# Second layer's one-hot pipeline: an earlier start for each bucket's loop buffers on the Vector engine, with a sixth column in the bucket table

A Trainium2 kernel in raw Bass, reviewed for correctness before it was run.

## The reference

~~~python
import numpy as np
import jax
import jax.numpy as jnp
def _softmax(x, axis=-1):
    return jax.nn.softmax(x, axis=axis)
def _gelu(x):
    return jax.nn.gelu(x, approximate=True)
def _silu(x):
    return jax.nn.silu(x)
def _sigmoid(x):
    return jax.nn.sigmoid(x)
def _layernorm(x, axis=-1, eps=1e-05):
    m = jnp.mean(x, axis=axis, keepdims=True)
    v = jnp.var(x, axis=axis, keepdims=True)
    return (x - m) / jnp.sqrt(v + eps)
def _scatter_add(tgt, idx, src, axis=0):
    return tgt.at[idx].add(src)
def _segment_sum(src, seg, n):
    return jax.ops.segment_sum(src, seg, n)
kernel_name = 'mk_gnn_resnorm_d2_gnn_r8_345a8e'
def setup_inputs(seed: int=0):
    np.random.seed(seed)
    _w = jnp.asarray
    def _rec_inputs():
        import jax
        import jax.numpy as jnp
        _gk = jax.random.key(seed)
        x = -0.0002117 + 1 * jax.random.normal(jax.random.fold_in(_gk, 1), (12500, 256), jnp.float32)
        _s = jax.random.randint(jax.random.fold_in(_gk, 2), (100000,), 0, 12500, jnp.int32)
        _d = jax.random.randint(jax.random.fold_in(_gk, 3), (100000,), 0, 12500, jnp.int32)
        _loop = jnp.arange(12500, dtype=jnp.int32)
        src = jnp.concatenate([_s, _d, _loop])
        dst = jnp.concatenate([_d, _s, _loop])
        _o = jnp.argsort(dst, stable=True)
        src = src[_o]
        dst = dst[_o]
        edge_attr_16 = 0.000196303 + 1.00016 * jax.random.normal(jax.random.fold_in(_gk, 12), (212500, 16), jnp.float32)
        edge_weight = jax.random.uniform(jax.random.fold_in(_gk, 14), (212500,), jnp.float32, 0.0, 0.03125)
        return (x, src, dst, edge_attr_16, edge_weight)
    x, src, dst, edge_attr_16, edge_weight = _rec_inputs()
    def _L0_gnn_setup():
        import jax, jax.numpy as jnp
        import numpy as np
        N = 12500
        E = 200000
        D = 256
        EDGE_DIM = 16
        BN_EPS = 1e-05
        key = jax.random.key(seed)
        k = jax.random.split(key, 8)
        s = 1.0 / np.sqrt(D).astype(np.float32)
        return {'h': jax.random.normal(k[0], (N, D), jnp.float32), 'edge_index': jax.random.randint(k[1], (2, E), 0, N, dtype=jnp.int64), 'edge_attr': jax.random.normal(k[2], (E, EDGE_DIM), jnp.float32), 'W1': jax.random.normal(k[3], (D, D), jnp.float32) * s, 'b1': jnp.zeros((D,), jnp.float32), 'W2': jax.random.normal(k[4], (D, D), jnp.float32) * s, 'b2': jnp.zeros((D,), jnp.float32), 'gamma': jnp.ones((D,), jnp.float32), 'beta': jnp.zeros((D,), jnp.float32), 'eps_gin': jnp.zeros((), jnp.float32)}
    _L0_gnn_all = _L0_gnn_setup()
    _L0_gnn_in = {k: v for k, v in _L0_gnn_all.items() if k in ('W1', 'b1', 'W2', 'b2', 'gamma', 'beta', 'eps_gin')}
    del _L0_gnn_all
    def _L1_gnn_setup():
        import jax, jax.numpy as jnp
        import numpy as np
        N_NODES = 12500
        N_EDGES = 400000
        D_IN = 256
        D_OUT = 256
        key = jax.random.key(seed)
        k1, k2, k3, k4, k5 = jax.random.split(key, 5)
        x = jax.random.normal(k1, (N_NODES, D_IN), dtype=jnp.float32)
        edge_row = jax.random.randint(k2, (N_EDGES,), 0, N_NODES, dtype=jnp.int32)
        edge_col = jax.random.randint(k3, (N_EDGES,), 0, N_NODES, dtype=jnp.int32)
        edge_val = jax.random.uniform(k4, (N_EDGES,), dtype=jnp.float32) / 32.0
        bound = 1.0 / np.sqrt(D_IN)
        weight = jax.random.uniform(k5, (D_IN, D_OUT), minval=-bound, maxval=bound, dtype=jnp.float32)
        return {'x': x, 'edge_row': edge_row, 'edge_col': edge_col, 'edge_val': edge_val, 'weight': weight}
    _L1_gnn_all = _L1_gnn_setup()
    _L1_gnn_in = {k: v for k, v in _L1_gnn_all.items() if k in ('weight',)}
    del _L1_gnn_all
    return {'x': x, 'src': src, 'dst': dst, 'edge_attr_16': edge_attr_16, 'edge_weight': edge_weight, 'L0_gnn_W1': _L0_gnn_in['W1'], 'L0_gnn_b1': _L0_gnn_in['b1'], 'L0_gnn_W2': _L0_gnn_in['W2'], 'L0_gnn_b2': _L0_gnn_in['b2'], 'L0_gnn_gamma': _L0_gnn_in['gamma'], 'L0_gnn_beta': _L0_gnn_in['beta'], 'L0_gnn_eps_gin': _L0_gnn_in['eps_gin'], 'L1_gnn_weight': _L1_gnn_in['weight']}
def reference(x, src, dst, edge_attr_16, edge_weight, L0_gnn_W1, L0_gnn_b1, L0_gnn_W2, L0_gnn_b2, L0_gnn_gamma, L0_gnn_beta, L0_gnn_eps_gin, L1_gnn_weight):
    import jax
    import jax.numpy as jnp
    def _L0_gnn_ref(h, edge_index, edge_attr, W1, b1, W2, b2, gamma, beta, eps_gin):
        import jax, jax.numpy as jnp
        import numpy as np
        N = 12500
        E = 200000
        D = 256
        EDGE_DIM = 16
        BN_EPS = 1e-05
        src, dst = (edge_index[0], edge_index[1])
        agg = jax.ops.segment_sum(h[src], dst, num_segments=N)
        z = (1.0 + eps_gin) * h + agg
        z = jax.nn.relu(z @ W1 + b1) @ W2 + b2
        mean = jnp.mean(z, axis=0)
        var = jnp.var(z, axis=0)
        z = (z - mean) * jax.lax.rsqrt(var + BN_EPS) * gamma + beta
        return z + h
    def _L1_gnn_ref(x, edge_row, edge_col, edge_val, weight):
        import jax, jax.numpy as jnp
        import numpy as np
        N_NODES = 12500
        N_EDGES = 400000
        D_IN = 256
        D_OUT = 256
        gathered = edge_val[:, None] * x[edge_col]
        support = jax.ops.segment_sum(gathered, edge_row, num_segments=N_NODES)
        out = jax.nn.relu(support @ weight)
        return out
    edge_index = jnp.stack([src, dst])
    x = _layernorm(x + _L0_gnn_ref(x, edge_index, edge_attr_16, L0_gnn_W1, L0_gnn_b1, L0_gnn_W2, L0_gnn_b2, L0_gnn_gamma, L0_gnn_beta, L0_gnn_eps_gin), axis=-1)
    x = _layernorm(x + _L1_gnn_ref(x, src, dst, edge_weight, L1_gnn_weight), axis=-1)
    return x
_drawn_inputs = setup_inputs
def setup_inputs(seed=0):
    import zlib
    import numpy as np
    out = dict(_drawn_inputs(seed))
    spreads = {'L0_gnn_b1': (0.0, 0.8),
     'L0_gnn_b2': (0.0, 0.8),
     'L0_gnn_gamma': (1.0, 0.2),
     'L0_gnn_beta': (0.0, 0.1)}
    factors = {'edge_weight': 4.042}
    for name, (base, spread) in spreads.items():
        noise = np.random.default_rng([zlib.crc32(name.encode()), seed]).standard_normal(out[name].shape)
        drawn = base * np.exp(spread * noise) if base else spread * noise
        out[name] = jnp.asarray(drawn.astype(out[name].dtype))
    for name, factor in factors.items():
        out[name] = (out[name] * factor).astype(out[name].dtype)
    return out
~~~

## The kernel before

This version passed the check below.

Parts that the change does not touch are left out, as marked.

~~~python
from contextlib import ExitStack
import numpy as np
import concourse.bass as bass
from concourse import mybir
P = 128
D = 256
KH = D // P
WIDE = D + 16
PAIR = 2 * P
RING = 32
HALF = RING // 2
AHEAD = HALF // 2
TWO = 2
GROUP = 4
XBUFS = 8
BW = 2
SUPER = 18
COLS = 2 * SUPER
THIRDS = 3
SPAN = COLS // THIRDS
PARTS = 6
HEADS = 4
WIDTH = COLS // PARTS
BATCH = 8
ALONE = 2 * TWO + BATCH
SLOTS = 64
BIG = 1 << 20
IN_RANGE = "the table's entries are clamped to the pairs of a sweep when they are computed"
IN_RANGE2 = "the buckets' chunks are counted from the edges, and all edges fill no more than these pairs"
NORM_EPS = 1e-5
# ... lines 31 to 39 left out
def gnn(nc, x, src, dst, edge_weight, w1, b1, w2, b2, gamma, beta, eps_gin, w3, lists, stage_dram, z_dram, x1_dram, out):
    f32, i32, bf16 = mybir.dt.float32, mybir.dt.int32, mybir.dt.bfloat16
    ALU = mybir.AluOpType
    ACT = mybir.ActivationFunctionType
    AX = mybir.AxisListType
    ds = bass.ds
    N, E = x.shape[0], src.shape[0]
    NT = -(-N // P)
    LAST = N - (NT - 1) * P
    NP, ROUNDS, PADP, NB = edge_sizes(E)
    ROWS = NB * P
    NBK, SPARE, ENTRIES = list_sizes(N, E)
    NB1 = NBK + 1
    NS = -(-NP // SUPER)
    FORE = NS // 2
    CHUNKS = E // P + 2 * NBK
    BLOCKS = -(-(-(-CHUNKS // (2 * RING)) * (2 * RING)) // P)
    BUCKET = BW * P
    assert NT == NBK * BW and NS * SUPER <= ROWS and NBK + COLS * P // SLOTS <= P and 2 * NS + 4 == NT and (-(-CHUNKS // (2 * RING)) + 1) * RING <= ROWS + RING
    assert RING == 32 and BATCH == 8 and NT % 2 == 0 and GROUP * XBUFS <= RING
    TURNS = 3 * 2 * -(-NB // 4)
    NG = -(-NT // GROUP)
    DUOS = NT // 2
    WORK = COLS * NBK // 2 + COLS * NBK // 4 + 2 * PARTS * WIDTH * P
    ZEROS = ENTRIES // (P * P)
    LG = NT - (NG - 1) * GROUP
    assert NG % 2 == 1 and NG > XBUFS
    ctx = ExitStack()
    with ctx:
        def sb(name, shape, dt):
            return ctx.enter_context(nc.sbuf_tensor(name, shape, dt))
        def sem(name):
            return ctx.enter_context(nc.semaphore(name))
# ... lines 73 to 77 left out
        ring_self = ring_rows[:, :, :, D]
        srcT = sb("srcT", [P, ROWS + RING, 2], i32)
        dstT = sb("dstT", [P, ROWS, 2], f32)
        wT = sb("wT", [P, ROWS, 2], f32)
# ... lines 82 to 94 left out
        col_f = sb("col_f", [P, SPAN, SPAN], f32)
        bucket_i = sb("bucket_i", [P, COLS], i32)
        local_i = sb("local_i", [P, COLS], i32)
        pad = sb("pad", [P, COLS], f32)
        bucket_f = sb("bucket_f", [P, COLS], f32)
        row_total = sb("row_total", [P, THIRDS, NB1], bf16)
        within = sb("within", [P, COLS], f32)
        key = sb("key", [P, COLS], f32)
        runs_i = sb("runs_i", [P, NB1], i32)
        runs_to = sb("runs_to", [P, NB1], f32)
        run_at = sb("run_at", [P, NB1], f32)
        first_slot = sb("first_slot", [P, NB1], f32)
        many = sb("many", [P, NB1], f32)
        place_f = sb("place_f", [P, COLS], f32)
        place_i = sb("place_i", [P, COLS], i32)
        parts_i = sb("parts_i", [P, 2, COLS], i32)
        current = sb("current", [P, 2, COLS], f32)
        tile_nodes = sb("tile_nodes", [P, 2, P], f32)
        tile_step = sb("tile_step", [P, 1], f32)
        ranks_f = sb("ranks_f", [P, THIRDS + 1, NB1], f32)
        slot_is = sb("slot_is", [P, 2, WIDTH, SLOTS], f32)
        filled = sb("filled", [P, NB1], f32)
        shifted = sb("shifted", [P, NB1 + 1], f32)
        jump = sb("jump", [P, NB1], f32)
        chosen = sb("chosen", [P, NB1], f32)
        taken = sb("taken", [P, NB1], f32)
        target_f = sb("target_f", [P, NS], f32)
        run_bucket = sb("run_bucket", [P, NS], f32)
        run_begin = sb("run_begin", [P, NS], f32)
        begin_row = sb("begin_row", [P, NB1], f32)
        region_i = sb("region_i", [P, NB1], i32)
        run_offset = sb("run_offset", [P, 1], f32)
        target = sb("target", [P, NS], i32)
        packed = sb("packed", [P, 2, 2 * SLOTS], f32)
        chunk_at = sb("chunk_at", [P, BLOCKS], f32)
        chunk_at_i = sb("chunk_at_i", [P, BLOCKS], i32)
        chunk_row = sb("chunk_row", [P, BLOCKS], f32)
        chunk_row_i = sb("chunk_row_i", [P, BLOCKS], i32)
        pairs_i = sb("pairs_i", [P, NB1], i32)
        first_chunk = sb("first_chunk", [P, NB1], f32)
        pairs_to = sb("pairs_to", [P, NB1], f32)
        first_pair = sb("first_pair", [P, NB1], f32)
        batches_i = sb("batches_i", [1, 3, NBK], i32)
        rounds_i = sb("rounds_i", [1, 2], i32)
        table2 = sb("table2", [1, NBK, 5], i32)
        work = sb("work", [P, WORK], f32)
        zero_row = sb("zero_row", [P, D], f32)
        all_ones = work[:, 3200:3200 + P]
        idx = sb("idx", [P, RING, 2], i32)
        ident = sb("ident", [P, P], f32)
        self_term = sb("self_term", [P, P], f32)
        iota_f = sb("iota_f", [P, BUCKET], f32)
        part_i = sb("part_i", [P, 1], i32)
        part_f = sb("part_f", [P, 1], f32)
        iota_i = work[:, 0:BUCKET].bitcast(i32)
        limit_i = work[:, BUCKET:BUCKET + NT + 1].bitcast(i32)
        col_i = work[:, 2000:2000 + SPAN * SPAN].bitcast(i32).rearrange("p (a b) -> p a b", a=SPAN)
        limit = work[:, 3400:3400 + NT + 1]
        sweep_i = work[0:1, 3600:3600 + NT + 1].bitcast(i32)
        sweep_f = work[0:1, 3800:3800 + NT + 1]
        below = work[:, 512:512 + NB * 2 * NT].rearrange("p (b a t) -> p b a t", a=2, t=NT)
        ones = sb("ones", [P, 1], f32)
        zeros = sb("zeros", [1, 2 * D], bf16)
        unsorted_p = sb("unsorted_p", [P, 1], f32)
        row = work[0:1, 4000:4000 + 9 * (NT + 1)].rearrange("p (a t) -> p a t", a=9)
        row_i = work[0:1, 5000:5000 + 3 * NT].bitcast(i32).rearrange("p (a t) -> p a t", a=3)
        flag = sb("flag", [1, 3], f32)
        table = sb("table", [1, NT, 10], i32)
        sweeps = sb("sweeps", [1, 1], i32)
        w1s = sb("w1s", [P, KH, D], f32)
        w2s = sb("w2s", [P, KH, D], f32)
        w3s = work[:, 8704:8704 + KH * D].rearrange("p (k n) -> p k n", k=KH)
        cols = sb("cols", [P, 4, KH], f32)
        eps_col = sb("eps_col", [P, 1], f32)
# ... lines 169 to 188 left out
        ps = ctx.enter_context(nc.psum_tensor("ps", [P, 8, 512], f32))
# ... lines 190 to 220 left out
        KEYS_AT = AHEAD * 2 * WIDE
        assert 2 * BLOCKS * P <= AHEAD * 2 * WIDE and RING * 2 <= 4 * P
        key_i = ring_f[:, KEYS_AT:KEYS_AT + BLOCKS * P].bitcast(i32).rearrange("p (b n) -> p b n", n=P)
        key_hi = ring_f[:, KEYS_AT + BLOCKS * P:KEYS_AT + 2 * BLOCKS * P].bitcast(i32).rearrange("p (b n) -> p b n", n=P)
        from_f = ring_f[:, KEYS_AT + BLOCKS * P:KEYS_AT + 2 * BLOCKS * P].rearrange("p (b n) -> p b n", n=P)
        into_f = ring_f[:, KEYS_AT:KEYS_AT + BLOCKS * P].rearrange("p (b n) -> p b n", n=P)
# ... lines 227 to 233 left out
        ones2 = work[:, at_ones:at_ones + (ALONE + 1) * 2 * BUCKET].rearrange("p (b c n) -> p b c n", c=2, n=BUCKET)
        loop2 = ones2[:, 0:2 * TWO]
        heads2 = ones2[:, 2 * TWO:ALONE]
        last2 = ones2[:, ALONE:ALONE + 1]
# ... lines 238 to 243 left out
        as_list = lambda of, at: of[:, at:at + one_list].rearrange("p (b e) -> p b e", b=NB)
        src_i = as_list(ring_f, HALF * 2 * WIDE).bitcast(i32)
        src_f = as_list(ring_f, HALF * 2 * WIDE + one_list)
        dst_i = as_list(ones_flat, 0).bitcast(i32)
        next_i = as_list(ones_flat, one_list).bitcast(i32)
        down_f = as_list(ones_flat, 2 * one_list)
        dst_f = as_list(work, NS * 2 * SLOTS)
# ... lines 251 to 331 left out
        s_onehot2 = sem("s_onehot2")
        s_added2 = sem("s_added2")
        s_bucket_nodes = sem("s_bucket_nodes")
        s_acc2 = sem("s_acc2")
# ... lines 336 to 338 left out
        s_sum2T = sem("s_sum2T")
        s_conv = sem("s_conv")
        s_res = sem("s_res")
        s_vst = sem("s_vst")
        s_vmv = sem("s_vmv")
        s_vsd = sem("s_vsd")
        s_vrs = sem("s_vrs")
        s_vn = sem("s_vn")
        s_y = sem("s_y")
        s_out = sem("s_out")
        s_passed = {e.engine: sem(f"s_passed_{n}") for n, e in (("dve", nc.vector), ("sp", nc.sync), ("pool", nc.gpsimd), ("act", nc.scalar), ("pe", nc.tensor))}
        block = ctx.enter_context(nc.Block())
        def entry(eng, j):
            _, values = nc.values_load_multi_w_load_instructions(
                table[0:1, ds(j, 1), :].rearrange("a t f -> a (t f)"), engines=[eng.engine], min_val=0, max_val=MOST)
            return values
        def in_tiles(j):
            return nc.s_assert_within(j, 0, NT - 1, skip_runtime_bounds_check_because=IN_RANGE)
        def entry2(eng, j):
            _, values = nc.values_load_multi_w_load_instructions(
                table2[0:1, ds(j, 1), :].rearrange("a t f -> a (t f)"), engines=[eng.engine], min_val=0, max_val=ROWS)
            return values
        N_INDICES = -(-BLOCKS // 4)
        N_LIST2 = 3 * N_INDICES
        def at_group(g, t):
            return ds((g & (XBUFS - 1)) * GROUP + t, 1)
        def stand(eng):
            eng.sem_inc(s_passed[eng.engine], 1)
        NEW, HEAD, M4, M2, END, OFF, COL, REP, PREV, MID = range(10)
        NEW2, M42, HEAD2, M22, END2 = range(5)
        MOST = PADP * NT
        @block.sync
        def _(sp):
            def edges(to, of, count, at, s):
                rows, rest = divmod(count, PAIR)
                full = rows // P
                n = 0
                if full:
                    sp.dma_start(to[:, 0:full, :], of[at:at + full * P * PAIR].rearrange("(b p e) -> p b e", p=P, e=PAIR)).then_inc(s, 16)
                    n += 1
                if rows % P:
                    sp.dma_start(to[0:rows % P, full, :], of[at + full * P * PAIR:at + rows * PAIR].rearrange("(p e) -> p e", e=PAIR)).then_inc(s, 16)
                    n += 1
                if rest:
                    sp.dma_start(to[rows % P:rows % P + 1, rows // P, 0:rest], of[at + rows * PAIR:at + count].rearrange("(p e) -> p e", p=1)).then_inc(s, 16)
                    n += 1
                return n
            sp.wait_ge(s_fill, 1)
            edges(src_i, src, E, 0, s_src)
            sp.wait_ge(s_fill, 5)
            edges(dst_i, dst, E, 0, s_dst)
            edges(next_i, dst, E - 1, 1, s_next)
            edges(w_f, edge_weight, E, 0, s_w)
            sp.wait_ge(s_cast, 1)
            sp.wait_ge(s_wrap, 2)
            for h in range(2):
                begin = h * HALF if h else AHEAD
                sp.dma_start(idx[:, begin:(h + 1) * HALF, :], srcT[:, begin:(h + 1) * HALF, :]).then_inc(s_idx[h], 16)
            sp.dma_start(x_pair[:, 0, :, :], x[0:2 * P, :].rearrange("(t p) d -> p t d", p=P)).then_inc(s_x_pair, 16)
# ... lines 398 to 403 left out
            def follow(n_sweeps):
                with sp.Fori(0, n_sweeps) as sweep:
                    with sp.Fori(0, ROUNDS) as i:
                        r = sweep * ROUNDS + i
                        for g in range(RING // TWO):
# ... lines 409 to 461 left out
            sp.wait_ge(s_list2, N_LIST2)
            with sp.Fori(0, rounds2) as r:
                for g in range(RING // TWO):
                    with sp.If(r * RING + g * TWO < pairs2):
# ... lines 466 to 474 left out
        def _(pool):
# ... lines 476 to 498 left out
            n_sweeps = pool.value_load(sweeps[0:1, 0:1], min_val=1, max_val=NT)
            with pool.Fori(1, n_sweeps * ROUNDS) as r:
                for h in range(2):
                    pool.wait_ge(s_idx[h], r * 16 + 16)
# ... lines 503 to 536 left out
            def gather2(q, c):
                nc.gpsimd.indirect_dma_start(
                    out=ring[:, q, c, :], out_offset=None, in_=x1_dram,
                    in_offset=bass.IndirectOffsetOnAxis(ap=idx[:, q, c:c + 1], axis=0)).then_inc(s_row2[q // TWO], 16)
            with pool.Fori(0, rounds2) as r:
                for h in range(2):
                    pool.wait_ge(s_idx2[h], r * 16 + 16)
                    stand(pool)
                    for q in range(h * HALF, (h + 1) * HALF, TWO):
                        if q == AHEAD:
                            pool.wait_ge(s_list2, N_LIST2)
                        with pool.If(r * RING + q < pairs2):
                            pool.wait_ge(s_added2, r * RING + q + 2)
                            stand(pool)
                            for b in range(TWO):
# ... lines 552 to 554 left out
        def _(dve):
# ... lines 556 to 592 left out
            dve.wait_ge(s_counted, 1)
            lo, end, slo, send, new, tmp, rep, off = (row[0:1, k, 0:NT] for k in range(8))
            setup(nc.vector.tensor_scalar(flag[0:1, 0:1], p_unsorted[0:1, :], 0.0, None, ALU.is_gt))
            setup(nc.vector.tensor_scalar(slo, p_counts[:, 0:NT], float(NP - 1), None, ALU.min))
# ... lines 597 to 600 left out
            sync()
            setup(nc.vector.tensor_tensor(end, sweep_f[0:1, 1:NT + 1], send, ALU.subtract))
            sync()
            setup(nc.vector.scalar_tensor_tensor(out=tmp, in0=lo, scalar=flag[0:1, 0:1], in1=slo, op0=ALU.mult, op1=ALU.add))
            setup(nc.vector.scalar_tensor_tensor(out=new, in0=end, scalar=flag[0:1, 0:1], in1=send, op0=ALU.mult, op1=ALU.add))
            sync()
            newly, begins, news_i, four_i, two_i = row[0:1, 8, 0:NT], lo, row_i[:, 0, :], row_i[:, 1, :], row_i[:, 2, :]
            setup(nc.vector.memset(newly, 0.0))
            sync()
            setup(nc.vector.tensor_copy(newly[:, 1:NT], new[:, 0:NT - 1]))
            sync()
            setup(nc.vector.tensor_tensor(rep, newly, tmp, ALU.subtract))
            setup(nc.vector.memset(begins, 1.0))
            setup(nc.vector.tensor_tensor(two_i, new, newly, ALU.subtract))
            sync()
            setup(nc.vector.tensor_tensor_scan(off, begins, rep, 0.0, ALU.mult, ALU.add))
            setup(nc.vector.tensor_scalar(news_i, two_i, 1, None, ALU.arith_shift_right))
            sync()
            setup(nc.vector.tensor_scalar(end, news_i, 2.0, float(BATCH), ALU.mult, ALU.min))
            setup(nc.vector.scalar_tensor_tensor(out=begins, in0=news_i, scalar=2.0, in1=newly, op0=ALU.mult, op1=ALU.add))
            setup(nc.vector.tensor_tensor(slo, newly, rep, ALU.subtract))
            sync()
            setup(nc.vector.scalar_tensor_tensor(out=four_i, in0=news_i, scalar=2.0, in1=end, op0=ALU.mult, op1=ALU.subtract))
            setup(nc.vector.tensor_tensor(slo, slo, off, ALU.add))
            sync()
            setup(nc.vector.tensor_scalar(two_i, four_i, 2, None, ALU.bitwise_and))
            setup(nc.vector.tensor_tensor(end, begins, end, ALU.subtract))
            sync()
            setup(nc.vector.tensor_tensor(send, end, two_i, ALU.subtract))
            sync()
            for column, of in ((NEW, newly), (HEAD, end), (M4, send), (M2, begins), (END, new), (OFF, off), (REP, rep)):
                setup(nc.vector.tensor_copy(table[0:1, :, column], of))
            setup(nc.vector.tensor_scalar(table[0:1, :, COL], sweep_f[0:1, 0:NT], flag[0:1, 0:1], None, ALU.mult))
            setup(nc.vector.memset(table[0:1, 0:1, PREV], 0))
            setup(nc.vector.memset(table[0:1, 0:2, MID], 0))
            setup(nc.vector.tensor_tensor(four_i, end, off, ALU.add))
            sync()
            setup(nc.vector.scalar_tensor_tensor(out=table[0:1, 2:NT, MID], in0=four_i[:, 0:NT - 2], scalar=float(2 * TWO), in1=slo[:, 1:NT - 1],
# ... lines 639 to 658 left out
            MEMBER_OPS, PLACE_OPS = 13, 22
# ... lines 660 to 793 left out
            FLAT_ROWS = SPAN * NBK // NB1
            many_at = flat[:, 0:FLAT_ROWS * NB1].rearrange("p (b j) -> p b j", j=NB1)
            def bucket_regions():
# ... lines 797 to 806 left out
                setup(nc.vector.tensor_tensor(begin_row[:, :], runs_to[:, :], region_i[:, :], ALU.subtract))
                setup(nc.vector.tensor_tensor(first_pair[:, :], pairs_to[:, :], pairs_i[:, :], ALU.subtract))
                sync()
                setup(nc.vector.tensor_scalar(begin_row[:, :], begin_row[:, :], 2.0, 2.0, ALU.mult, ALU.add))
                setup(nc.vector.tensor_scalar(first_chunk[:, :], first_pair[:, :], 2.0, None, ALU.mult))
                sync()
            def run_targets():
# ... lines 814 to 818 left out
                for n0 in range(0, NS, FLAT_ROWS):
                    for n in range(n0, min(n0 + FLAT_ROWS, NS)):
                        setup(nc.vector.scalar_tensor_tensor(out=many_at[:, n - n0, :], in0=iota_f[:, 0:NB1], scalar=run_bucket[:, n:n + 1],
                                                             in1=jump[:, :], op0=ALU.is_lt, op1=ALU.mult,
                                                             accum_out=run_begin[:, n:n + 1]))
                    sync()
                setup(nc.vector.scalar_tensor_tensor(out=target[:, :], in0=target_f[:, :], scalar=run_offset[:, 0:1], in1=run_begin[:, :],
                                                     op0=ALU.add, op1=ALU.add))
                sync()
            def chunk_rows():
                setup(nc.vector.tensor_tensor(shifted[:, 1:NB1 + 1], begin_row[:, :], first_chunk[:, :], ALU.subtract))
                setup(nc.vector.tensor_scalar(rounds_i[:, 0:1], first_pair[0:1, NBK:NB1], float(RING - 1), float(RING), ALU.add, ALU.max))
                setup(nc.vector.tensor_copy(rounds_i[:, 1:2], first_pair[0:1, NBK:NB1]))
                setup(nc.vector.tensor_scalar(batches_i[:, 0, :], pairs_i[0:1, 0:NBK], 1, None, ALU.arith_shift_right))
                setup(nc.vector.tensor_copy(table2[0:1, :, NEW2], first_pair[0:1, 0:NBK]))
                setup(nc.vector.tensor_copy(table2[0:1, :, END2], pairs_to[0:1, 0:NBK]))
                sync()
                setup(nc.vector.tensor_tensor(jump[:, :], shifted[:, 1:NB1 + 1], shifted[:, 0:NB1], ALU.subtract))
                setup(nc.vector.tensor_scalar(rounds_i[:, 0:1], rounds_i[:, 0:1], 5, None, ALU.arith_shift_right))
                setup(nc.vector.tensor_scalar(chosen[0:1, 0:NBK], batches_i[:, 0, :], 2.0, float(BATCH), ALU.mult, ALU.min))
                setup(nc.vector.scalar_tensor_tensor(out=pairs_to[0:1, 0:NBK], in0=batches_i[:, 0, :], scalar=2.0, in1=first_pair[0:1, 0:NBK],
                                                     op0=ALU.mult, op1=ALU.add))
                sync()
                setup(nc.vector.scalar_tensor_tensor(out=batches_i[:, 1, :], in0=batches_i[:, 0, :], scalar=2.0, in1=chosen[0:1, 0:NBK],
                                                     op0=ALU.mult, op1=ALU.subtract))
                setup(nc.vector.tensor_tensor(first_pair[0:1, 0:NBK], pairs_to[0:1, 0:NBK], chosen[0:1, 0:NBK], ALU.subtract))
                sync()
                setup(nc.vector.tensor_scalar(batches_i[:, 2, :], batches_i[:, 1, :], TWO, None, ALU.bitwise_and))
                setup(nc.vector.tensor_copy(table2[0:1, :, HEAD2], first_pair[0:1, 0:NBK]))
                sync()
                setup(nc.vector.tensor_tensor(taken[0:1, 0:NBK], first_pair[0:1, 0:NBK], batches_i[:, 2, :], ALU.subtract))
                sync()
                setup(nc.vector.tensor_copy(table2[0:1, :, M42], taken[0:1, 0:NBK]))
                for b0 in range(0, BLOCKS, FLAT_ROWS):
                    for b in range(b0, min(b0 + FLAT_ROWS, BLOCKS)):
                        setup(nc.vector.scalar_tensor_tensor(out=many_at[:, b - b0, :], in0=first_chunk[:, :], scalar=chunk_at[:, b:b + 1],
                                                             in1=jump[:, :], op0=ALU.is_le, op1=ALU.mult, accum_out=chunk_row[:, b:b + 1]))
                    sync()
                setup(nc.vector.tensor_tensor(chunk_row_i[:, :], chunk_row[:, :], chunk_at[:, :], ALU.add))
                sync()
                nc.vector.tensor_copy(table2[0:1, :, M22], pairs_to[0:1, 0:NBK]).then_inc(s_targets, 1)
            def regions_and_targets():
                bucket_regions()
                run_targets()
            def block(k, old, fore):
                members(k)
                if old >= 1:
                    keyed(k - 1)
                if old >= 5:
                    z_stats(k - 5)
                places(k, fore)
                take(k)
            for k in range(5):
                block(k, k, True)
            with dve.Fori(5, FORE) as k:
                block(k, 5, True)
            setup(nc.vector.memset(filled[:, NBK:NB1], float(SPARE + P * SLOTS)))
            sync()
            with dve.Fori(FORE, NS) as k:
                block(k, 5, False)
            keyed(NS - 1)
            regions_and_targets()
            chunk_rows()
            with dve.Fori(NS - 5, DUOS - 1) as m:
                z_stats(m)
            dve.wait_ge(s_z, DUOS)
# ... lines 885 to 936 left out
                if coming:
                    affine_high(g + 2, coming, half)
            dve.wait_ge(s_affine, 1)
            affine_high(0, GROUP, None)
            dve.wait_ge(s_xin, 2)
            nc.vector.tensor_scalar(zn[:, 1, :, P:D], z_group[:, GROUP:2 * GROUP, P:D],
                                    scale[:, 1:2], shift[:, 1:2], ALU.mult, ALU.add).then_inc(s_zn_high, 1)
            add_group(0, GROUP, 0)
            stats_group(0, GROUP)
            affine_high(2, GROUP, 0)
            norm_group(1, 1, GROUP, GROUP)
            with dve.Fori(1, NG // 2 - 1) as h:
                norm_group(2 * h, 0, GROUP, GROUP)
                norm_group(2 * h + 1, 1, GROUP, GROUP)
            norm_group(NG - 3, 0, GROUP, LG)
            norm_group(NG - 2, 1, GROUP, 0)
            norm_group(NG - 1, 0, LG, 0)
            factors_group(NG - 1, LG)
            dve.wait_ge(s_rows2, 16 * BLOCKS)
            for some in (slice(0, 4), slice(4, BLOCKS)):
                setup(nc.vector.tensor_copy(key_i[:, some, :], rows2[:, some, :, 0]))
                sync()
                setup(nc.vector.tensor_scalar(key_hi[:, some, :], key_i[:, some, :], 8, None, ALU.arith_shift_right))
                sync()
                nc.vector.tensor_copy(from_f[:, some, :], key_hi[:, some, :]).then_inc(s_keys, 1)
            setup(nc.vector.tensor_scalar(key_i, key_i, BUCKET - 1, None, ALU.bitwise_and))
            sync()
            nc.vector.tensor_copy(into_f, key_i).then_inc(s_keys, 1)
            def steps2(j):
                new, m4, head, m2, end = entry2(dve, j)
                def weighted(to, p, n):
                    at = nc.s_assert_within(p, 0, ROWS - n, skip_runtime_bounds_check_because=IN_RANGE2)
                    for b in range(n):
                        for c in range(2):
                            last = nc.vector.tensor_scalar(to[:, b, c, :], bucket_nodes, dstT[:, ds(at + b, 1), c], wT[:, ds(at + b, 1), c],
                                                           ALU.is_equal, ALU.mult)
                    last.then_inc(s_onehot2, n)
                with dve.If(new < m4):
                    with dve.Fori(new, m4, 2 * TWO) as p:
                        for b in range(0, 2 * TWO, TWO):
                            dve.wait_ge(s_added2, p + (b + RING - TWO))
                            weighted(loop2[:, b:b + TWO], p + b, TWO)
                with dve.If(m4 < head):
                    dve.wait_ge(s_added2, m4 + (RING - TWO))
                    stand(dve)
                    weighted(loop2[:, 0:TWO], m4, TWO)
                dve.wait_ge(s_added2, new + RING)
                stand(dve)
                for g in range(HEADS):
                    with dve.If(head + (2 * g + 1) < m2):
                        weighted(heads2[:, 2 * g:2 * g + TWO], head + 2 * g, TWO)
                with dve.If(m2 < end):
                    weighted(last2, m2, 1)
            def finish(i):
                mine = x1_bucket[:, ds(i & 7, 1), :, :].rearrange("p a t d -> p (a t) d")
                dve.wait_ge(s_x1_in, i * 16 + 16)
                stand(dve)
                dve.wait_ge(s_conv, i + 1)
                nc.vector.scalar_tensor_tensor(out=mine, in0=p_conv[:, :, 0:D], scalar=0.0, in1=mine, op0=ALU.max, op1=ALU.add).then_inc(s_res, 1)
                dve.wait_ge(s_res, i + 1)
                stand(dve)
                for t in range(BW):
                    nc.vector.bn_stats(lstats[:, t, :], x1_bucket[:, ds(i & 7, 1), t, :].rearrange("p a d -> p (a d)")).then_inc(s_vst, 1)
                dve.wait_ge(s_vst, (i + 1) * BW)
                stand(dve)
                for t in range(BW):
                    nc.vector.bn_aggr(lmv[:, t, :], lstats[:, t, :]).then_inc(s_vmv, 1)
            def factors(i, late):
# ... lines 1005 to 1024 left out
            for j in range(6):
                bucket(j, j)
            with dve.Fori(6, NBK) as j:
                bucket(j, 6)
            for i in range(NBK - 4, NBK - 1):
# ... lines 1030 to 1033 left out
        def _(pe):
# ... lines 1035 to 1066 left out
            def sum_tile(j, bank, others):
                new, head, m4, m2, end, off, _, rep, _, _ = entry(pe, j)
                if not (isinstance(j, int) and j < 2):
                    pe.wait_ge(s_agg, j - 1)
# ... lines 1071 to 1084 left out
                with pe.If(rep > 0):
                    add(new - 1, shared_of[bank], 1, False)
                with pe.If(new < m4):
                    with pe.Fori(new, m4, 2 * TWO) as p:
                        for b in range(0, 2 * TWO, TWO):
                            add(p + b, loop_of[:, b:b + TWO], TWO, True)
                with pe.If(m4 < head):
                    add(m4, loop_of[:, 0:TWO], TWO, True)
                for g in range(HEADS):
                    with pe.If(head + (2 * g + 1) < m2):
                        add(head + 2 * g, heads_of[bank][:, 2 * g:2 * g + 2], TWO, True)
                    others[g]()
                with pe.If(m2 < end):
                    add(m2, last_of[bank], 1, True)
            def turn(m, t):
                pe.wait_ge(s_agg, 2 * m + t + 1)
# ... lines 1101 to 1189 left out
            for k in range(5):
                two_tiles(k, k)
            with pe.Fori(5, NS) as k:
                two_tiles(k, 5)
            for k in range(NS, DUOS):
# ... lines 1195 to 1208 left out
                    for m in range(KH):
                        last = nc.tensor.transpose(ps[:, half * GROUP + t, m * P:(m + 1) * P], zn[:, half, t, m * P:(m + 1) * P], ident[:, :])
                    last.then_inc(s_znT, 1)
            turn_group(0, GROUP, 0, True)
            turn_group(1, GROUP, 1, True)
            with pe.Fori(1, NG // 2) as h:
                turn_group(2 * h, GROUP, 0, False)
                turn_group(2 * h + 1, GROUP, 1, False)
            turn_group(NG - 1, LG, 0, False)
            pe.wait_ge(s_u, NT)
            def turn_lists():
                n = 0
                for of in (from_f, into_f, None):
                    for b0 in range(0, BLOCKS, 4):
                        if n >= 4:
                            pe.wait_ge(s_list2, n - 3)
                        if of is from_f:
                            pe.wait_ge(s_keys, 1 if n == 0 else 2)
                        if of is into_f:
                            pe.wait_ge(s_keys, 3)
                        for b in range(b0, min(b0 + 4, BLOCKS)):
                            last = nc.tensor.transpose(ps[:, n % 4, (b - b0) * P:(b - b0 + 1) * P],
                                                       rows2[:, b, :, 1] if of is None else of[:, b, :], ident[:, :])
                        last.then_inc(s_rows2T, 1)
                        n += 1
            turn_lists()
            pe.wait_ge(s_targets, 1)
            pe.wait_ge(s_w3, 16)
            def sum_bucket(j, bank, others):
                new, m4, head, m2, end = entry2(pe, j)
                to = acc2[bank]
                nc.tensor.matmul(to, zeros[0:1, 0:P], zeros[0:1, :], start=True, stop=True)
                def add(p, ones_of, n):
                    pe.wait_ge(s_landed2, p + n)
                    pe.wait_ge(s_onehot2, p + n)
                    for b in range(n):
                        for c in range(2):
                            for t in range(BW):
                                last = nc.tensor.matmul(to[:, t * D:(t + 1) * D], ones_of[:, b, c, t * P:(t + 1) * P],
                                                        ring[:, ds((p + b) & (RING - 1), 1), c, :].rearrange("p a d -> p (a d)"),
                                                        start=False, stop=True, skip_group_check=True)
                    last.then_inc(s_added2, n)
                with pe.If(new < m4):
                    with pe.Fori(new, m4, 2 * TWO) as p:
                        for b in range(0, 2 * TWO, TWO):
                            add(p + b, loop2[:, b:b + TWO], TWO)
                with pe.If(m4 < head):
                    add(m4, loop2[:, 0:TWO], TWO)
                for g in range(HEADS):
                    with pe.If(head + (2 * g + 1) < m2):
                        add(head + 2 * g, heads2[:, 2 * g:2 * g + TWO], TWO)
                    others[g]()
                with pe.If(m2 < end):
                    add(m2, last2, 1)
                pe.wait_ge(s_diagonal, j + 1)
                pe.wait_ge(s_x1_in, j * 16 + 16)
                stand(pe)
                for t in range(BW):
                    last = nc.tensor.matmul(to[:, t * D:(t + 1) * D], diagonal[:, bank, t, :],
# ... lines 1268 to 1286 left out
            def bucket(j, bank, n):
# ... lines 1288 to 1298 left out
                sum_bucket(j, bank, [part_a, part_b, part_c, part_d])
            pe.sem_inc(s_added2, RING)
            bucket(0, 0, 0)
            bucket(1, 1, 1)
            with pe.Fori(1, NBK // 2) as h:
                bucket(2 * h, 0, 2)
                bucket(2 * h + 1, 1, 2)
# ... lines 1306 to 1311 left out
        def _(act):
# ... lines 1313 to 1395 left out
            def ones_of_tile(j, bank, between=None):
                new, head, m4, m2, end, off, col, rep, prev, mid = entry(act, j)
                act.wait_ge(s_tile_nodes, j + 1)
                act.wait_ge(s_added, mid + BATCH)
# ... lines 1400 to 1412 left out
                with act.If(rep > 0):
                    far(new - 1, shared_of[bank], 1, False)
                    near(new - 1, shared_of[bank], 1)
                with act.If(new < m4):
                    with act.Fori(new, m4, 2 * TWO) as p:
                        for b in range(0, 2 * TWO, TWO):
                            act.wait_ge(s_added, p + off + (b + BATCH - TWO))
                            stand(act)
                            far(p + b, loop_of[:, b:b + TWO], TWO)
                            near(p + b, loop_of[:, b:b + TWO], TWO)
                with act.If(m4 < head):
                    act.wait_ge(s_added, m4 + off + (BATCH - TWO))
                    stand(act)
                    far(m4, loop_of[:, 0:TWO], TWO)
                    near(m4, loop_of[:, 0:TWO], TWO)
                for g in range(HEADS):
                    if g == HEADS // 2:
# ... lines 1430 to 1432 left out
                        stand(act)
                    with act.If(head + (2 * g + 1) < m2):
                        far(head + 2 * g, heads_of[bank][:, 2 * g:2 * g + 2], TWO)
                        near(head + 2 * g, heads_of[bank][:, 2 * g:2 * g + 2], TWO)
                with act.If(m2 < end):
                    far(m2, last_of[bank], 1)
                    near(m2, last_of[bank], 1)
                act.wait_ge(s_far, end + off)
                stand(act)
                nc.scalar.activation(tile_nodes[:, bank, :], tile_nodes[:, bank, :], ACT.Identity, bias=tile_step[:, 0:1]).then_inc(s_tile_nodes, 1)
# ... lines 1443 to 1474 left out
            for k in range(6):
                two_tiles(k, k)
            with act.Fori(6, NS) as k:
                two_tiles(k, 6)
            two_tiles(NS, 6)
# ... lines 1480 to 1533 left out
            norm_group(1, 1, GROUP, GROUP)
            with act.Fori(1, NG // 2 - 1) as h:
                norm_group(2 * h, 0, GROUP, GROUP)
                norm_group(2 * h + 1, 1, GROUP, GROUP)
# ... lines 1538 to 1604 left out
            for j in range(6):
                bucket(j, j % 2, j)
            with act.Fori(3, NBK // 2) as h:
                bucket(2 * h, 0, 6)
                bucket(2 * h + 1, 1, 6)
# ... lines 1610 to 1619 left out
def kernel(x, src, dst, edge_attr_16, edge_weight, L0_gnn_W1, L0_gnn_b1, L0_gnn_W2, L0_gnn_b2,
           L0_gnn_gamma, L0_gnn_beta, L0_gnn_eps_gin, L1_gnn_weight):
    import concourse.bacc as bacc
    from concourse.bass_utils import run_bass_kernel_spmd
    nc = bacc.Bacc("TRN2", target_bir_lowering=False, num_devices=1)
# ... lines 1625 to 1628 left out
    for name, a in given.items():
# ... lines 1630 to 1632 left out
        args.append(nc.dram_tensor(f"in_{name}", a.shape, mybir.dt.from_np(a.dtype), kind="ExternalInput").ap())
    n = arrays["in_x"].shape[0]
    out = nc.dram_tensor("out", (n, D), mybir.dt.float32, kind="ExternalOutput").ap()
    entries = list_sizes(n, arrays["in_src"].shape[0])[2]
    groups = -(-edge_sizes(arrays["in_src"].shape[0])[0] // SUPER)
    lists = nc.dram_tensor("lists", (entries, 2), mybir.dt.float32, kind="Internal").ap()
    stage_dram = nc.dram_tensor("stage_dram", (groups, P, 2 * SLOTS), mybir.dt.float32, kind="Internal").ap()
    x1_dram = nc.dram_tensor("x1_dram", (-(-n // P) * P, D), mybir.dt.float32, kind="Internal").ap()
    z_dram = nc.dram_tensor("z_dram", (-(-n // P), P, D), mybir.dt.float32, kind="Internal").ap()
# ... lines 1642 to 1644 left out
~~~

## The change

In the second graph layer the Vector engine builds weighted one-hot blocks into `loop2`, `heads2` and `last2`, and the Tensor engine consumes them bucket by bucket. The first two writes of `loop2` in a bucket used to wait until nearly all pairs of the previous bucket had been added, although that bucket stops using `loop2` at its `head`. The change stores each bucket's predecessor's head as `PREV2` in `table2`. It peels the first trip of the loop and lets that trip wait only for `prev_head + RING`, so one-hot building overlaps the previous bucket's head and tail matmuls.

~~~diff
--- before.py
+++ after.py
@@ -135,9 +135,9 @@
         pairs_to = sb("pairs_to", [P, NB1], f32)
         first_pair = sb("first_pair", [P, NB1], f32)
         batches_i = sb("batches_i", [1, 3, NBK], i32)
         rounds_i = sb("rounds_i", [1, 2], i32)
-        table2 = sb("table2", [1, NBK, 5], i32)
+        table2 = sb("table2", [1, NBK, 6], i32)
         work = sb("work", [P, WORK], f32)
         zero_row = sb("zero_row", [P, D], f32)
         all_ones = work[:, 3200:3200 + P]
         idx = sb("idx", [P, RING, 2], i32)
@@ -364,9 +364,9 @@
             return ds((g & (XBUFS - 1)) * GROUP + t, 1)
         def stand(eng):
             eng.sem_inc(s_passed[eng.engine], 1)
         NEW, HEAD, M4, M2, END, OFF, COL, REP, PREV, MID = range(10)
-        NEW2, M42, HEAD2, M22, END2 = range(5)
+        NEW2, M42, HEAD2, M22, END2, PREV2 = range(6)
         MOST = PADP * NT
         @block.sync
         def _(sp):
             def edges(to, of, count, at, s):
@@ -844,8 +844,10 @@
                 setup(nc.vector.tensor_tensor(first_pair[0:1, 0:NBK], pairs_to[0:1, 0:NBK], chosen[0:1, 0:NBK], ALU.subtract))
                 sync()
                 setup(nc.vector.tensor_scalar(batches_i[:, 2, :], batches_i[:, 1, :], TWO, None, ALU.bitwise_and))
                 setup(nc.vector.tensor_copy(table2[0:1, :, HEAD2], first_pair[0:1, 0:NBK]))
+                setup(nc.vector.memset(table2[0:1, 0:1, PREV2], 0))
+                setup(nc.vector.tensor_copy(table2[0:1, 1:NBK, PREV2], first_pair[0:1, 0:NBK - 1]))
                 sync()
                 setup(nc.vector.tensor_tensor(taken[0:1, 0:NBK], first_pair[0:1, 0:NBK], batches_i[:, 2, :], ALU.subtract))
                 sync()
                 setup(nc.vector.tensor_copy(table2[0:1, :, M42], taken[0:1, 0:NBK]))
@@ -962,18 +964,22 @@
             setup(nc.vector.tensor_scalar(key_i, key_i, BUCKET - 1, None, ALU.bitwise_and))
             sync()
             nc.vector.tensor_copy(into_f, key_i).then_inc(s_keys, 1)
             def steps2(j):
-                new, m4, head, m2, end = entry2(dve, j)
+                new, m4, head, m2, end, prev_head = entry2(dve, j)
                 def weighted(to, p, n):
                     at = nc.s_assert_within(p, 0, ROWS - n, skip_runtime_bounds_check_because=IN_RANGE2)
                     for b in range(n):
                         for c in range(2):
                             last = nc.vector.tensor_scalar(to[:, b, c, :], bucket_nodes, dstT[:, ds(at + b, 1), c], wT[:, ds(at + b, 1), c],
                                                            ALU.is_equal, ALU.mult)
                     last.then_inc(s_onehot2, n)
                 with dve.If(new < m4):
-                    with dve.Fori(new, m4, 2 * TWO) as p:
+                    dve.wait_ge(s_added2, prev_head + RING)
+                    stand(dve)
+                    for b in range(0, 2 * TWO, TWO):
+                        weighted(loop2[:, b:b + TWO], new + b, TWO)
+                    with dve.Fori(new + 2 * TWO, m4, 2 * TWO) as p:
                         for b in range(0, 2 * TWO, TWO):
                             dve.wait_ge(s_added2, p + (b + RING - TWO))
                             weighted(loop2[:, b:b + TWO], p + b, TWO)
                 with dve.If(m4 < head):
@@ -1234,9 +1240,9 @@
             turn_lists()
             pe.wait_ge(s_targets, 1)
             pe.wait_ge(s_w3, 16)
             def sum_bucket(j, bank, others):
-                new, m4, head, m2, end = entry2(pe, j)
+                new, m4, head, m2, end, _ = entry2(pe, j)
                 to = acc2[bank]
                 nc.tensor.matmul(to, zeros[0:1, 0:P], zeros[0:1, :], start=True, stop=True)
                 def add(p, ones_of, n):
                     pe.wait_ge(s_landed2, p + n)
~~~

## The check

The check is the build for the chip, then a run in the instruction-level simulator with its race detector on. The run must end, and the outputs must be finite and agree with the reference within bounds. The ways it can end:

A. it passes
B. a data race: two accesses to the same memory (SBUF, PSUM or DRAM) that nothing orders, a PSUM bank conflict among them
C. a semaphore race: a wait that different increments can meet, or an increment or clear that is not ordered with a wait and can change what the wait sees
D. deadlock or hang: instructions wait on each other for ever, whether the build finds the cycle, the simulator stops, or the run times out
E. NaN or inf turns up in an output or on the way
F. wrong values: finite, but they differ from the reference by more than the check allows
G. a read of memory that was never written or still holds another tile's data, or an access out of bounds
H. the build refuses the kernel: no space, an operand or instruction that the hardware rules do not allow, or a check of the builder such as low-precision accumulation
I. the chip stops the program with an error

## The review, before the run

**Reuse of `loop2` (highest risk).** DVE writes it and PE reads it in `add`, whose last matmul carries `last.then_inc(s_added2, n)`. The counter starts at RING through `pe.sem_inc(s_added2, RING)`.
- A bucket reads `loop2` only for pairs in [new, head); the rest use `heads2` and `last2`. Once `s_added2 >= prev_head + RING`, every earlier read of all four slots is done.
- If the previous bucket never used `loop2`, its head equals its `new`, so the wait still covers older buckets.
- For bucket 0 the wait is RING. That needs PE's initial increment, as the old waits (RING-2, then RING) did, so first use of the aliased `work` bytes is ordered as before.

**Later trips.** At p = new+4, b=0 waits for new+2 added pairs and b=2 for new+4. Those are the pairs that last used slots 0:2 and 2:4.

The `m4 < head` branch waits for m4-2 added pairs. With no loop in this bucket, that is new-2. A previous bucket that used `loop2` has eight head pairs after it, so prev_head <= new-8. Safe.

**`heads2` and `last2`.** `dve.wait_ge(s_added2, new + RING)` still precedes them. Safe.

**Increment counts.** The peeled trip adds 2+2 to `s_onehot2` and the loop starts four pairs later, so the total per bucket is unchanged. Increments stay in pair order, so PE's `s_onehot2 >= p + n` cannot be met by a later pair. Only DVE raises this semaphore, and only PE raises `s_added2`.

**Deadlock.** For j >= 1 the new threshold is no higher than the waits it replaces. For j = 0 it equals the stricter old one. DVE program order is otherwise unchanged, so no new cycle appears.

**`PREV2` contents.** After the `sync()`, `first_pair` holds the heads, because it was just overwritten with `pairs_to - chosen`. The copy shifts 48 entries into rows 1..48 and the memset fills row 0, so nothing is unwritten. Another `sync()` follows before the M22 copy that raises `s_targets`. The f32 to i32 cast holds small exact integers within 0..ROWS.

**Unpacking.** Both visible `entry2` callers take six values. `entry` already loads ten on PE and ACT, so six is no new kind of load.

**Space.** `table2` grows from 980 to 1176 bytes in the free dimension. The heavy aliasing into `work` suggests a full SBUF, but 196 bytes is little. The left-out allocations prevent an exact sum.

**Least trusted: `dve.Fori(new + 2 * TWO, m4, 2 * TWO)`.** It can now have zero trips; before, `If(new < m4)` guaranteed at least one.
- A full bucket has about 16 to 18 pairs, giving m4 = new+8 and one remaining trip.
- The last bucket has 12500 - 48·256 = 212 nodes, or about 14 pairs. With 12 to 15 pairs, m4 = new+4 and the loop is empty.
- If `Fori` tested only at the bottom, DVE would add four extra to `s_onehot2`. PE could then read `heads2` too early: a data race, with wrong sums behind it.
- The guards on the other dynamic loops, and the max with RING for `rounds_i`, hint at caution. They do not prove a bottom test. A loop over runtime bounds normally tests before entry, and the peel was written as if it does.

This is the one suspicion that no visible line closes.

**Numerics.** The same one-hots and the same matmul order give the same values.

Chances: A 77%, B 9%, C 3%, D 3%, E 0%, F 2%, G 1%, H 5%, I 0%.
Forecast: A

## The result

The version failed with a data race.

~~~text
RaceCondition: Single-core race (core 0)
WRITE(work) without proper synchronization with prior op READ(work) which is PE instruction #8509, but this WRITE is only synchronized with PE instructions through #8507.
Prior Instruction I-17483 :  PE Matmult out=[dt.float32@ps_set+256:[[4096, 128], [1, 256]]] in=[dt.float32@ring_set:R[PE_tmp_17480][[17408, 128], [1, 256]], dt.float32@work_set+1152:[[10539, 128], [1, 128]]] start_tensor_calc=False stop_tensor_calc=True tile_size=(128, 128) tile_position=(0, 0) 
Current Instruction I-6747 : DVE TensorScalarPtr out=[dt.float32@work_set+1024:[[10539, 128], [1, 256]]] in=[dt.float32@ps_set+3072:[[4096, 128], [1, 256]], dt.float32@dstT_set:R[DVE_tmp_6752][[1792, 128], [2, 1]], dt.float32@wT_set:R[DVE_tmp_6754][[1792, 128], [2, 1]]] op0=AluOpType.is_equal reverse0=False op1=AluOpType.mult reverse1=False apply_transpose=False is_tensor_scalar_addr=False is_scalar_tensor_tensor=False is_tensor_tensor_scan=False negate_second_output=False 
~~~

## The repair

A later version passed the same check. Against the failing version:

~~~diff
--- before.py
+++ after.py
@@ -972,18 +972,19 @@
                         for c in range(2):
                             last = nc.vector.tensor_scalar(to[:, b, c, :], bucket_nodes, dstT[:, ds(at + b, 1), c], wT[:, ds(at + b, 1), c],
                                                            ALU.is_equal, ALU.mult)
                     last.then_inc(s_onehot2, n)
                 with dve.If(new < m4):
                     dve.wait_ge(s_added2, prev_head + RING)
                     stand(dve)
                     for b in range(0, 2 * TWO, TWO):
                         weighted(loop2[:, b:b + TWO], new + b, TWO)
+                with dve.If(new + 2 * TWO < m4):
                     with dve.Fori(new + 2 * TWO, m4, 2 * TWO) as p:
                         for b in range(0, 2 * TWO, TWO):
                             dve.wait_ge(s_added2, p + (b + RING - TWO))
                             weighted(loop2[:, b:b + TWO], p + b, TWO)
                 with dve.If(m4 < head):
                     dve.wait_ge(s_added2, m4 + (RING - TWO))
                     stand(dve)
                     weighted(loop2[:, 0:TWO], m4, TWO)
                 dve.wait_ge(s_added2, new + RING)
~~~

## Why

**Fault.** The change starts the remaining trips at `with dve.Fori(new + 2 * TWO, m4, 2 * TWO) as p:`, guarded only by `dve.If(new < m4)`. When `m4` equals `new + 4`, that range is empty. `Fori` runs its body once all the same. Its implementation is not shown, but the repair does nothing except skip this empty range, and that version passed. If `Fori` tested before entry, the added `If` would change nothing.

**Which bucket.** `table2` is built from the pair count.
- A bucket of 256 nodes holds, self edges aside, about 256·16 = 4096 edges, or 16 to 17 pairs of 256. Sixteen to nineteen pairs give `m4 = new + 8`, so one real trip remains.
- The last bucket, j = 48, holds 12500 - 48·256 = 212 nodes, self edges aside about 212·16 = 3392 edges, or 13 to 14 pairs. With 14, `batches_i[:, 0, :]` is 7, `chosen` is 8, the remainder is 6 and its bit 2 is set. So `head = new + 6` and `m4 = new + 4`.
- The loop there is empty, and the branch `m4 < head` is taken.

**Order of events in that bucket.**
1. The peeled trip fills `loop2` slots 0 to 3 and brings `s_onehot2` to new+4.
2. The unwanted trip has p = new+4. It waits for new+RING+2, rewrites slots 0:2 and raises `s_onehot2` to new+6.
3. It then waits for new+RING+4, rewrites slots 2:4 and raises `s_onehot2` to new+8. DVE is now ordered after PE's group new+2, and no further.
4. PE's `add(m4, loop2[:, 0:TWO], TWO)` waits for `s_onehot2` of m4+2 = new+6. The unwanted trip has already supplied that, so PE reads slots 0:2.
5. DVE enters `m4 < head`. Its wait, `m4 + (RING - TWO)` = new+RING+2, already holds. It writes slots 0:2 again while PE reads them.

**Fit with the message.** The DVE write covers `work_set+1024`, 256 wide: one block of one slot. The PE read at `work_set+1152` is that block's second half, t = 1. PE's matmuls run in the order b, c, t. If #8507 is the last matmul of group new+2, #8508 and #8509 are b=0, c=0, t=0 and t=1 of the group at m4. The output `ps_set+256` also suits an even bucket, which uses bank 0.

This fit needs `at_ones` to be 1024, `acc2[0]` to start at `ps_set+0` and the numbers to count only matmuls. The lines shown settle none of these.

**The repair.** `with dve.If(new + 2 * TWO < m4):` skips the loop when no trip remains. If `m4` equals `new`, it skips it too. DVE then raises `s_onehot2` once per pair again, so PE cannot read slots 0:2 before the `m4 < head` write. This is a cure: the extra writes and the extra count of four disappear. Moving the loop out of the first `If` adds nothing beyond that.

The sixth column, the copy into `PREV2`, the unpacking and the wait for `prev_head + RING` are unchanged in the version that passed. They have nothing to do with the fault.

**Not settled.** The bucket's real pair count, and which of the `weighted` calls I-6747 comes from, are inferred. The inflated count would also let PE reach `heads2` before it is written; the run stopped before showing that (not run).

## On a chip

Likely harmful, depending on timing. The reported overwrite carries the same pair's values, but by the code the surplus of four in `s_onehot2` would let the Tensor engine use `heads2` blocks still holding the previous bucket's one-hots, giving wrong sums with no error (not run). The Trainium skill's page "Trainium Architecture — The Big Picture" says engines are ordered only by semaphores and that unsynchronised access to shared memory is a real hazard.

## The review in hindsight

The review named the cause and chose the wrong letter. It picked out this `Fori`, found the last bucket with `m4 = new+4`, and foresaw four surplus increments and a race. It then judged the case unlikely: "A loop over runtime bounds normally tests before entry, and the peel was written as if it does." No line of the kernel shown supports that rule.

The kernel spoke against it. `pe.If(new < m4)`, `act.If(new < m4)` and the old DVE code each wrap a `Fori` over the same bounds; a loop that tests first needs no such guard. `rounds_i` is forced up with `float(RING - 1), float(RING), ALU.add, ALU.max`, which makes at least one round after the shift. `sweeps` is loaded with `min_val=1`. The review named the guards and the max with RING, said that they "hint at caution", and gave B 9%.

One smaller slip follows from the same assumption. The `m4 < head` branch was passed as "Safe" without asking what an extra trip would do before it, so the collision on `loop2` slots 0:2 was missed. The race that the review described was on `heads2`; the tool reported a block whose offset fits `loop2`.

## What to carry to other kernels

When a trip is peeled off a loop with runtime bounds, work out the smallest remaining count with real data, the short last group included, and see whether an empty range is guarded. In this kernel, by the evidence of the message and the repair, an empty range still ran `Fori`'s body once. If every other runtime loop stands under an `If` or has its count forced to one or more, take that as the loop's contract. An extra trip does more than rewrite a buffer: its semaphore increments can release the consumer early.
